# A change to a kernel

A Trainium2 kernel in raw Bass. Each change is traced through the code before it is run; then its result is given, and at the end why.

## The inputs

The reference program's inputs, by name, type and shape:

~~~text
x: float32 [4, 256, 128]
ctx_1024: float32 [4, 512, 128]
mask_1xSxS2_bk1: bool [1, 256, 512]
L0_xattn_Wq: float32 [128, 1024]
L0_xattn_bq: float32 [1024]
L0_xattn_Wk: float32 [128, 1024]
L0_xattn_bk: float32 [1024]
L0_xattn_Wv: float32 [128, 1024]
L0_xattn_bv: float32 [1024]
L0_xattn_Wo: float32 [1024, 128]
L0_xattn_bo: float32 [128]
L0_ffn_w_gate: float32 [128, 8]
L0_ffn_b_gate: float32 [8]
L0_ffn_W1: float32 [8, 128, 512]
L0_ffn_b1: float32 [8, 512]
L0_ffn_W2: float32 [8, 512, 128]
L0_ffn_b2: float32 [8, 128]
~~~

## The kernel

This version passes the check below. Parts that the changes do not touch are left out, as marked.

~~~python
from contextlib import ExitStack
import concourse.bass as bass
from concourse import mybir
from concourse.alu_op_type import AluOpType as ALU
ACT = mybir.ActivationFunctionType
AX = mybir.AxisListType
F32 = mybir.dt.float32
BF16 = mybir.dt.bfloat16
I32 = mybir.dt.int32
U8 = mybir.dt.uint8
P = 128
BANK = 512
# ... lines 13 to 16 left out
def xattn_moe(nc, x, ctx_in, mask, Wq, bq, Wk, bk, Wv, bv, Wo, bo,
              w_gate, b_gate, W1, b1, W2, b2, out):
    B, S, D = x.shape
    SK = ctx_in.shape[1]
    HD = Wq.shape[1]
    DH = 64
    H = HD // DH
    E = w_gate.shape[1]
    F = W1.shape[2]
    QT = S // P
    NT = B * QT
    N = NT * P
    FT = HD // P
    HC = F // P
    SCALE = DH ** -0.5
    MEAN, RSTD, PROB, INDEX = D, D + 1, D + 2, D + 3
# ... lines 33 to 38 stand in the diff
            return stack.enter_context(nc.sbuf_tensor(name, shape, dt))
        def sem(name):
            return stack.enter_context(nc.semaphore(name))
        banks = [stack.enter_context(nc.psum_tensor(f"bank{i}", [P, BANK], F32)) for i in range(8)]
        score_bank = [[banks[0], banks[1]], [banks[2], banks[3]]]
# ... lines 44 to 49 stand in the diff
        ctx_all = sb("ctx_all", [P, SK // P, D])
        wq_sb = sb("wq_sb", [P, HD])
        wk_sb = sb("wk_sb", [P, HD])
# ... lines 53 to 55 left out
        NB = 3 * FT + E * HC
        bias_rows = sb("bias_rows", [NB, P])
        wg_sb = sb("wg_sb", [P, E])
# ... lines 59 to 62 left out
        ident = sb("ident", [P, P])
        ident_bf = sb("ident_bf", [P, P], BF16)
        ones = sb("ones", [P, P])
        ones_bf = sb("ones_bf", [P, P], BF16)
        before = sb("before", [P, P], BF16)
# ... lines 68 to 75 left out
        mean_var = sb("mean_var", [P, NT, nc.vector.BN_AGGR_DIM])
        var_eps = sb("var_eps", [P, NT])
        rstd = sb("rstd", [P, NT])
        normed = sb("normed", [P, NT, D])
        normed_T = sb("normed_T", [P, N])
        x_bo = sb("x_bo", [P, NT, D])
        bias_T = sb("bias_T", [P, NB])
        bq_scaled = sb("bq_scaled", [P, FT])
        row_min = sb("row_min", [P, QT])
        far_min = sb("far_min", [P, 1])
        blown = sb("blown", [P, QT])
        dead_row = sb("dead_row", [P, QT])
        short_flag = sb("short_flag", [1, 1], I32)
        mask_bias = sb("mask_bias", [P, QT, BANK], BF16)
        ctx_T = sb("ctx_T", [P, BANK])
        q_T = sb("q_T", [P, 2, FT, S])
        zero_padded = sb("zero_padded", [P, FT * 2 * SK])
# ... lines 93 to 95 left out
        VO_BLOCKS = H * SK // P
        vo = sb("vo", [P, VO_BLOCKS, D])
        neg_max = sb("neg_max", [P, 2, 2, 8])
        row_sum = sb("row_sum", [P, 2, 2, 8])
        inv_sum = sb("inv_sum", [P, 2, 2, 8])
        probs = sb("probs", [P, 2, 2, BANK])
        probs_T = sb("probs_T", [P, 2, BANK])
# ... lines 103 to 107 left out
        normed2 = sb("normed2", [P, QT, D])
        normed2_T = sb("normed2_T", [P, S])
        logits = sb("logits", [P, QT, E])
# ... lines 111 to 116 left out
        onehot = sb("onehot", [P, QT, E], BF16)
        seen = sb("seen", [P, E], BF16)
        ranks = sb("ranks", [P, QT, E])
        rank = sb("rank", [P, QT])
        row_of = sb("row_of", [P, NT], I32)
        counts = sb("counts", [1, E])
# ... lines 123 to 145 left out
        regions = nc.dram_tensor("regions", [(E + 1) * N, ROW], F32).ap()
        x_loaded, mask_loaded, tail_loaded, biases_loaded = map(sem, ("x_loaded", "mask_loaded", "tail_loaded", "biases_loaded"))
        wq_loaded, wk_loaded, wv_loaded, wo_loaded, bo_loaded = map(sem, ("wq_loaded", "wk_loaded", "wv_loaded", "wo_loaded", "bo_loaded"))
# ... lines 149 to 155 stand in the diff
        var2_ready, rstd2_ready, h_ready = sem("var2_ready"), sem("rstd2_ready"), sem("h_ready")
        router_filled, router_drained = sem("router_filled"), sem("router_drained")
        gate_max_ready, gate_sum_ready = sem("gate_max_ready"), sem("gate_sum_ready")
        onehot_ready, seen_ready, rows_ready, table_ready = map(sem, ("onehot_ready", "seen_ready", "rows_ready", "table_ready"))
        regions_cleared, scattered = sem("regions_cleared"), sem("scattered")
        tile_loaded = [sem(f"tile_loaded{i}") for i in range(TILES)]
        slot_ready, turned, turn_drained = sem("slot_ready"), sem("turned"), sem("turn_drained")
        staged, hid_filled, relu_done = sem("staged"), sem("hid_filled"), sem("relu_done")
        y_filled, plus_ready, result_ready, result_scattered = map(sem, ("y_filled", "plus_ready", "result_ready", "result_scattered"))
        tokens_ready = sem("tokens_ready")
        def semaphores(name):
            return {signal: sem(f"{name}_{signal}") for signal in (
                "ctx_loaded", "mask_ready", "filled", "drained", "odd_drained", "scored", "max_ready",
                "exp_done", "inv_ready", "normalised", "turn_filled", "turn_drained", "out_filled", "dve_done")}
# ... lines 170 to 174 left out
        def number(W, b, j, g):
            return (b * QT + j) * groups(W) + g
        def steps(W):
            rotation = [work_bank, turn_bank[0], turn_bank[1]]
            turn = 0
            def rotating(stages):
                nonlocal turn
# ... lines 182 to 233 stand in the diff
                    if b == B - 1:
                        yield "rank", b - 1
                    yield "out", held
                    if b < B - 1:
                        yield "ln2", b
                    held = None
# ... lines 240 to 247 left out
        def _(sp):
# ... lines 249 to 269 left out
            with sp.If(flag == 0):
                for b in range(B):
                    if b:
                        sp.wait_ge(full["drained"], work_until(SK, ("ctx", b - 1)))
                    sp.dma_start(ctx_all[:], ctx_in[b].rearrange("(t p) d -> p t d", p=P)).then_inc(full["ctx_loaded"], 16)
            sp.wait_ge(table_ready, 1)
            sp.wait_ge(scattered, 16 * NT)
# ... lines 277 to 280 left out
        def _(pool):
            pool.memset(ident[:], 0.0).then_inc(cleared, 1)
            pool.memset(ones[:], 1.0).then_inc(consts_made, 1)
            pool.memset(minus_half[:], -0.5).then_inc(consts_made, 1)
# ... lines 285 to 295 stand in the diff
            pool.memset(empty_row[:, :, INDEX], float(N)).then_inc(more_consts, 1)
            pool.iota(falling[:], [[0, QT], [-1, E]], base=E, channel_multiplier=0,
                      allow_small_or_imprecise_dtypes=True).then_inc(more_consts, 1)
# ... lines 299 to 306 left out
            pool.memset(seen[:], 0.0).then_inc(more_consts, 1)
# ... lines 308 to 314 left out
            pool.tensor_tensor(x_bo[:], x_tok[:].rearrange("p b j d -> p (b j) d"), bo_wide[:].to_broadcast([P, NT, D]),
                               ALU.add).then_inc(x_bo_ready, 1)
# ... lines 317 to 326 left out
            def attention(W, signals):
                HB = heads_a_bank(W)
                for j in range(QT):
                    hidden_keys = mask_u8[:, j, SK - W:SK].unsqueeze(1).to_broadcast([P, HB, W])
                    last = pool.tensor_scalar(mask_bias[:, j, :].rearrange("p (h w) -> p h w", w=W),
# ... lines 332 to 338 stand in the diff
                        inv = inv_sum[:, n % 2, r, 0:HB].unsqueeze(2).to_broadcast([P, HB, W])
                        pool.tensor_tensor(p, p, inv, ALU.mult).then_inc(signals["normalised"], 1)
                    elif kind == "ln2":
# ... lines 342 to 344 left out
            pool.wait_ge(flag_ready, 1)
# ... lines 346 to 375 left out
        def _(act):
            act.dma_start(bias_rows[0:FT, :], bq.rearrange("(m p) -> m p", p=P)).then_inc(biases_loaded, 16)
            act.dma_start(bias_rows[FT:2 * FT, :], bk.rearrange("(m p) -> m p", p=P)).then_inc(biases_loaded, 16)
            act.dma_start(bias_rows[2 * FT:3 * FT, :], bv.rearrange("(m p) -> m p", p=P)).then_inc(biases_loaded, 16)
# ... lines 380 to 385 stand in the diff
                    last = act.activation(exps[:, j, :], logits[:, j, :], ACT.Exp, bias=gate_neg_max[:, j:j + 1],
                                          accum_out=gate_sum[:, j:j + 1])
                last.then_inc(gate_sum_ready, 1)
            def attention(W, signals):
                HB = heads_a_bank(W)
                width = SK if W == SK else B * W
                def exponentials(n, r):
                    act.wait_ge(signals["max_ready"], 2 * n + r + 1)
                    if n >= 2:
                        act.wait_ge(signals["turn_filled"], 2 * (n - 2) + r + 1)
                    for i in range(HB):
                        c = slice(i * W, (i + 1) * W)
                        last = act.activation(probs[:, n % 2, r, c], score_bank[n % 2][r][:, c], ACT.Exp,
                                              bias=neg_max[:, n % 2, r, i:i + 1],
                                              accum_out=row_sum[:, n % 2, r, i:i + 1])
# ... lines 401 to 407 stand in the diff
                            to, from_ = kv_full[DH:P, stage[1], 1, :], bank[DH:P, :]
                        else:
                            to = (k_short if stage[0] == "k" else v_short)[DH:P, stage[1] + i, :, 1, :]
                            from_ = bank[DH:P, i * width:(i + 1) * width].rearrange("p (b k) -> p b k", b=B)
# ... lines 412 to 441 stand in the diff
            flag = act.value_load(short_flag[0:1, 0:1], min_val=0, max_val=1)
            with act.If(flag == 1):
                attention(TAIL, short)
# ... lines 445 to 447 left out
            def turned_rows(i):
                act.wait_ge(turned, i + 1)
                act.activation(rows_T[:, i * P:(i + 1) * P], banks[4 + i % 2][:, 0:P], ACT.Copy).then_inc(turn_drained, 1)
            def relu(i):
# ... lines 452 to 454 left out
                for c in range(HC):
                    act.activation(hidden[:, i % 2, c * P:(c + 1) * P], banks[i % 2][:, c * P:(c + 1) * P], ACT.Relu,
                                   bias=b1_stage[:, i % 3, c:c + 1]).then_inc(relu_done, 1)
# ... lines 458 to 465 left out
                relu_tile(i)
            for i in range(NT, TILES):
                with act.If(used > i):
# ... lines 469 to 491 stand in the diff
                if b == 0:
                    pe.wait_ge(more_consts, 10)
                pe.wait_ge(onehot_ready, b + 1)
# ... lines 495 to 501 stand in the diff
                    last = pe.matmul(ranked, ones_bf[:], seen[:], start=False, stop=True)
                last.then_inc(router_filled, 1)
            def attention(W, signals):
                HB = heads_a_bank(W)
# ... lines 506 to 508 left out
                count_at = {}
                def claim(bank, *reads):
                    for signal, value in free_when.get(id(bank), ()):
                        pe.wait_ge(signal, value)
                    free_when[id(bank)] = reads
                def work(stage, bank):
# ... lines 515 to 517 left out
                    kv = stage[0] in ("k", "v")
                    odd += kv
                    claim(bank, (signals["drained"], count), *([(signals["odd_drained"], odd)] if kv else []))
                    if stage[0] == "ctx":
                        if W == SK:
                            pe.wait_ge(signals["ctx_loaded"], 16 * (stage[1] + 1))
# ... lines 524 to 529 left out
                    elif kv:
                        weights = wk_sb if stage[0] == "k" else wv_sb
                        if stage[1] == 0:
                            pe.wait_ge(wk_loaded if stage[0] == "k" else wv_loaded, 16)
                            pe.wait_ge(signals["drained"], max(n for s, n in count_at.items() if s[0] == "ctx"))
                        for i in range(BANK // width):
# ... lines 536 to 554 stand in the diff
                            pe.wait_ge(signals["drained"], max(n for s, n in count_at.items() if s[0] == "v"))
                            pe.wait_ge(signals["odd_drained"], odd)
                            if b == 0:
                                pe.wait_ge(wo_loaded, 16)
                        for k in range(4):
                            blk = c * 4 + k
                            if W == SK:
                                h, t = blk // (SK // P), blk % (SK // P)
                                m, values = h // 2, kv_full[:, h // 2, h % 2, t * P:(t + 1) * P]
                            else:
                                m, values = blk, v_short[:, blk, b, :, :].rearrange("p r k -> p (r k)")
                            last = pe.matmul(bank[:, k * D:(k + 1) * D], values, wo_sb[:, m, :], start=True, stop=True)
                    last.then_inc(signals["filled"], 1)
# ... lines 568 to 576 stand in the diff
                        if n >= 2:
                            pe.wait_ge(signals["exp_done"], 2 * (n - 2) + r + 1)
                        pe.matmul(bank[:], ident_bf[:], mask_bias[:, j, :], start=True, stop=False, skip_group_check=True)
# ... lines 580 to 589 left out
                        last.then_inc(signals["scored"], 1)
                def turn(b, j, g, r):
# ... lines 592 to 599 left out
                def output(b, j, g):
# ... lines 601 to 604 left out
                            pe.wait_ge(signals["drained"], count_at["vo", b, 2 * groups(W) - 1])
                    base = 0 if W == SK else (b % 2) * 8
                    for r in range(2):
                        pe.wait_ge(signals["turn_drained"], turns - 1 + r)
# ... lines 609 to 613 left out
                    last.then_inc(signals["out_filled"], 1)
                for kind, at, *rest in steps(W):
# ... lines 616 to 618 left out
                        score(*at)
                    elif kind == "turn":
                        turn(*at, rest[0])
# ... lines 622 to 634 stand in the diff
            with pe.If(flag == 1):
# ... lines 636 to 649 stand in the diff
                pe.wait_ge(slot_ready, i + 1)
                pe.transpose(banks[4 + i % 2][:, 0:P], slot_normed[:, i, :], ident[:]).then_inc(turned, 1)
            def hidden_tile(i):
                if i + 1 < TILES:
                    turn_rows(i + 1)
                pe.wait_ge(turn_drained, i + 1)
# ... lines 656 to 691 left out
        def _(dve):
            def chained(signal):
                links = 0
                def after(instruction):
                    nonlocal links
                    links += 1
                    instruction.then_inc(signal, 1)
# ... lines 699 to 705 stand in the diff
                last = dve.bn_stats(stats[:, t, :], x_flat[:, t, :])
            after(last)
            for t in range(NT):
                last = dve.bn_aggr(mean_var[:, t, :], stats[:, t, :])
            after(last)
# ... lines 711 to 722 stand in the diff
                    last = dve.bn_stats(stats2[:, j, :], token_rows[:, QT * b + j, 0:D])
                return last
            def second_aggregate():
# ... lines 726 to 728 left out
            def second_variance():
                dve.tensor_scalar(var_eps2[:], mean_var2[:, :, 1], EPS, None, ALU.add).then_inc(var2_ready, 1)
            def second_normalise(b):
                dve.wait_ge(rstd2_ready, b + 1)
                if b:
                    dve.wait_ge(router_filled, 3 * (b - 1) + 1)
                for j in range(QT):
                    last = dve.tensor_scalar(normed2[:, j, :], token_rows[:, QT * b + j, 0:D], mean_var2[:, j, 0:1],
                                             rstd2[:, j:j + 1], ALU.subtract, ALU.mult)
# ... lines 738 to 745 stand in the diff
                if b == 0:
# ... lines 747 to 753 stand in the diff
                dve.wait_ge(gate_max_ready, b + 1)
                after(dve.tensor_tensor(below_max[:], logits[:], wide(gate_neg_max[:]), ALU.add))
# ... lines 756 to 758 left out
                dve.tensor_tensor(onehot[:], falling[:], wide(chosen[:]), ALU.is_equal).then_inc(onehot_ready, 1)
                dve.wait_ge(gate_sum_ready, b + 1)
# ... lines 761 to 767 stand in the diff
                dve.scalar_tensor_tensor(out=row_of[:, QT * b:QT * (b + 1)], in0=chosen[:], scalar=float(N), in1=rank[:],
                                         op0=ALU.mult, op1=ALU.add).then_inc(rows_ready, 1)
                after(dve.tensor_tensor(seen[:], seen[:], onehot[:, 0, :], ALU.add))
                dve.tensor_tensor(seen[:], seen[:], onehot[:, 1, :], ALU.add).then_inc(seen_ready, 1)
            def attention(W, signals):
                HB = heads_a_bank(W)
                width = SK if W == SK else B * W
                count = 0
# ... lines 776 to 796 stand in the diff
                        if W == SK:
                            to = kv_full[0:DH, stage[1]:stage[1] + 1, 0, :]
# ... lines 799 to 802 left out
                        if W != SK:
                            from_ = bank[0:DH, :].rearrange("p (m k) -> p m k", k=W)
                            bias = bias_T[0:DH, col:col + many].unsqueeze(2).unsqueeze(3).to_broadcast([DH, many, B, W])
                            to = to.rearrange("p (m b) k -> p m b k", b=B)
# ... lines 807 to 833 stand in the diff
                                              score_bank[n % 2][r][:].rearrange("p (h w) -> p h w", w=W),
                                              AX.X, ALU.max, negate=True).then_inc(signals["max_ready"], 1)
                        if n == 0:
                            after(dve.tensor_reduce(row_min[:], mask_u8[:], AX.X, ALU.min))
# ... lines 838 to 846 stand in the diff
                            if b == 0 and j == 0:
                                dve.wait_ge(x_bo_ready, 1)
                            dve.wait_ge(signals["out_filled"], number(W, *at) + 1)
                            dve.scalar_tensor_tensor(out=token_rows[:, b * QT + j, 0:D], in0=out_bank[:, 0:D],
                                                     scalar=dead_row[:, j:j + 1], in1=x_bo[:, b * QT + j, :],
                                                     op0=ALU.add, op1=ALU.add).then_inc(x1_ready, 1)
                    elif kind == "ln2":
# ... lines 854 to 861 stand in the diff
                        place(at, after)
            dve.wait_ge(flag_ready, 1)
# ... lines 864 to 867 left out
                attention(SK, full)
            after(second_statistics(B - 1))
# ... lines 870 to 879 stand in the diff
            after(dve.tensor_reduce(end_of[:], pairs[:], AX.X, ALU.add))
            after(dve.tensor_tensor(passed[:], tile_index[:], end_of[:].unsqueeze(1).to_broadcast([1, TILES, E]), ALU.is_ge))
# ... lines 882 to 887 left out
            dve.scalar_tensor_tensor(out=first_row[:], in0=first_f[:], scalar=-float(P), in1=row_f[:], op0=ALU.mult,
                                     op1=ALU.add).then_inc(table_ready, 1)
            dve.wait_ge(table_ready, 1)
            dve.wait_ge(experts_loaded, 48)
            def normalise_slots(i):
                dve.wait_ge(tile_loaded[i], 16)
                dve.tensor_scalar(slot_normed[:, i, :], tile_rows[:, i, 0:D], tile_rows[:, i, MEAN:MEAN + 1],
                                  tile_rows[:, i, RSTD:RSTD + 1], ALU.subtract, ALU.mult).then_inc(slot_ready, 1)
# ... lines 896 to 954 left out
~~~

## The check

Each version is built for the chip and then run in the instruction-level simulator with its race detector on. The run must end, and the outputs must be finite and agree with the reference within bounds. A version can fail by a data race, a semaphore race, a deadlock, NaN or inf, wrong values, a read of memory that it has not written, or a refusal by the build. The simulator fills memory that was never written with NaN and refuses most reads of bytes that still belong to an earlier tile. The race detector takes semaphore waits and drains, with what follows from them, as order. Queue order serves between TensorE's matmuls and transposes, except in the row-tile case below; on another engine it does not order a compute instruction's write after an earlier compute instruction's read, whatever the distance. It also counts as data races, when nothing orders them, two engines on one PSUM bank and 32-partition quadrant, reads included; two matmuls from different row tiles of one tiling mode into one bank and quadrant; and two Pool instructions in which different Q7 cores both read or both write the same 16 partitions, the cores being counted from each operand's start partition. A wait on an engine's compute instruction covers its earlier compute instructions. Most reads of SBUF or PSUM bytes last written under another tensor's name are refused, padding included.

## Change 1, to the kernel above

~~~diff
--- before.py
+++ after.py
@@ -33,6 +33,7 @@
     ROW = D + 4
     TILES = NT + E - 1
     SPARE = TILES - NT
+    DVE_ZEROS = FT * SK * 5 // 8
     assert D == P and FT * 2 == H and QT == 2 and F == BANK and SPARE * P <= N
     with ExitStack() as stack:
         def sb(name, shape, dt=F32):
@@ -44,6 +45,11 @@
         turn_bank = [banks[4], banks[5]]
         work_bank = banks[6]
         out_bank = banks[7]
+        normed_bank = out_bank[:, D:D + QT * P]
+        logits_bank, ranks_bank, counts_bank = (out_bank[:, D + QT * P + i * QT * E:D + QT * P + (i + 1) * QT * E]
+                                                for i in range(3))
+        x_bank = turn_bank
+        q0_bank = banks[0:4]
         x_tok = sb("x_tok", [P, B, QT, D])
         mask_u8 = sb("mask_u8", [P, QT, SK], U8)
         ctx_tail = sb("ctx_tail", [P, 2, D])
@@ -149,7 +155,8 @@
         router_loaded, experts_loaded = sem("router_loaded"), sem("experts_loaded")
         cleared, consts_made, more_consts = sem("cleared"), sem("consts_made"), sem("more_consts")
         var_ready, rstd_ready, normed_ready, x_bo_ready = map(sem, ("var_ready", "rstd_ready", "normed_ready", "x_bo_ready"))
-        pre_filled, pre_drained = sem("pre_filled"), sem("pre_drained")
+        bias_filled, bias_ready, flag_filled = sem("bias_filled"), sem("bias_ready"), sem("flag_filled")
+        x_filled, x_drained, q0_filled, q0_drained = map(sem, ("x_filled", "x_drained", "q0_filled", "q0_drained"))
         far_min_ready, flag_ready, zeros_ready = sem("far_min_ready"), sem("flag_ready"), sem("zeros_ready")
         dve_done = sem("dve_done")
         x1_ready = sem("x1_ready")
@@ -182,52 +189,54 @@
                 for stage in stages:
                     yield "work", stage, rotation[turn % 3]
                     turn += 1
-            def single(stages):
-                for stage in stages:
-                    yield "work", stage, work_bank
             keys = [("k", m) for m in range(0, FT, 1 if W == SK else 2)]
             values = [("v", m) for m in range(0, FT, 1 if W == SK else 2)]
             held = None
             for b in range(B):
                 if W == SK:
+                    room = []
                     yield from rotating([("ctx", b)] + values + [("vo", b, c) for c in range(2 * groups(W))] + keys)
-                elif b == 0:
-                    yield from rotating([("ctx", 0)] + keys)
-                if b == 0:
-                    yield from rotating([("x", 0), ("x", 1)])
-                if W == SK or b == 0:
-                    yield from rotating([("q", b, m) for m in range(0, FT, 2)])
+                    if b:
+                        yield from rotating([("q", b, m) for m in range(0, FT, 2)])
+                else:
+                    room = [("vo", b, 0), ("vo", b, 1)] + [("q", b + 1, m) for m in range(0, FT, 2) if b + 1 < B]
+                    if b == 0:
+                        yield from rotating([("ctx", 0)] + keys)
                 for j in range(QT):
                     for g in range(groups(W)):
-                        ahead = W != SK and b + 1 < B
-                        yield "score", (b, j, g)
+                        now = (b, j, g)
+                        yield "score", now
+                        yield "exp", now, 0
                         if W != SK and b == 0 and j == 0:
-                            yield from rotating(values + [("vo", 0, 0), ("vo", 0, 1)])
-                        if g == 0 and j == 0:
-                            if b >= 2:
-                                yield "rank", b - 2
-                            if ahead:
-                                yield from single([("q", b + 1, 0), ("q", b + 1, 2)])
-                        if g == 0 and j == 1:
-                            if b >= 1:
-                                yield "h_T", b - 1
-                            if ahead:
-                                yield from single([("q", b + 1, 6)])
+                            yield from rotating(values[:2])
+                            yield "exp", now, 1
+                            yield from rotating(values[2:])
+                        else:
+                            yield "exp", now, 1
                         if held:
                             yield "turn", held, 0
                             yield "turn", held, 1
-                        if ahead and g == 0:
-                            yield from single([("q", b + 1, 4)] if j == 0 else [("vo", b + 1, 0)])
+                        if g == 0 and j == 0 and b >= 2:
+                            yield "rank", b - 2
+                        if g == 0 and j == 1 and b >= 1:
+                            yield "normalise", b - 1
+                        if room:
+                            yield "work", room.pop(0), work_bank
+                        yield "inverse", now, 0
+                        if g == 0 and j == 1 and b >= 1:
+                            yield "h_T", b - 1
                         if held:
                             yield "out", held
+                        if room:
+                            yield "work", room.pop(0), turn_bank[0]
                         if g == 0 and j == 0 and b >= 1 and W != SK:
                             yield "ln2", b - 1
-                        if g == 0 and j == 1:
-                            if b >= 1:
-                                yield "logits", b - 1
-                            if ahead:
-                                yield from single([("vo", b + 1, 1)])
-                        held = (b, j, g)
+                        if g == 0 and j == 1 and b >= 1:
+                            yield "logits", b - 1
+                        yield "inverse", now, 1
+                        if room:
+                            yield "work", room.pop(0), turn_bank[1]
+                        held = now
                 if W == SK or b == B - 1:
                     yield "turn", held, 0
                     yield "turn", held, 1
@@ -285,11 +294,12 @@
             pool.wait_ge(cleared, 1)
             pool.affine_select(out=ident[:], in_=ident[:], compare_op=ALU.not_equal, fill=1.0, base=0,
                                pattern=[[-1, P]], channel_multiplier=1).then_inc(consts_made, 1)
-            pool.memset(zero_padded[:, FT * SK:2 * FT * SK], 0.0).then_inc(zeros_ready, 1)
+            pool.memset(zero_padded[:, 0:FT * SK], 0.0).then_inc(zeros_ready, 1)
+            pool.memset(zero_padded[:, FT * SK + DVE_ZEROS:2 * FT * SK], 0.0).then_inc(zeros_ready, 1)
             pool.wait_ge(consts_made, 3)
-            pool.tensor_copy(ident_bf[:], ident[:]).then_inc(consts_made, 1)
             pool.wait_ge(var_ready, 1)
             pool.tensor_tensor(rstd[:], var_eps[:], minus_half[:], ALU.pow).then_inc(rstd_ready, 1)
+            pool.tensor_copy(ident_bf[:], ident[:]).then_inc(consts_made, 1)
             pool.memset(empty_row[:], 0.0).then_inc(cleared, 1)
             pool.memset(ones_bf[:], 1.0).then_inc(more_consts, 1)
             pool.wait_ge(cleared, 2)
@@ -332,7 +342,7 @@
                                               hidden_keys, MASKED, None, ALU.mult)
                 last.then_inc(signals["mask_ready"], 1)
                 for kind, at, *rest in steps(W):
-                    if kind == "turn":
+                    if kind == "inverse":
                         n, r = number(W, *at), rest[0]
                         pool.wait_ge(signals["inv_ready"], 2 * n + r + 1)
                         p = probs[:, n % 2, r, :].rearrange("p (h w) -> p h w", w=W)
@@ -380,6 +390,9 @@
             act.dma_start(bias_rows[3 * FT:NB, :], b1.rearrange("e (c p) -> (e c) p", p=P)).then_inc(biases_loaded, 16)
             act.dma_start(wq_sb[:], Wq).then_inc(wq_loaded, 16)
             act.dma_start(bo_wide[:], bo.partition_broadcast(P).unsqueeze(1)).then_inc(bo_loaded, 16)
+            for i in range(2):
+                act.wait_ge(x_filled, i + 1)
+                act.activation(normed_T[:, i * BANK:(i + 1) * BANK], x_bank[i][:], ACT.Copy).then_inc(x_drained, 1)
             def gate_sums(b):
                 act.wait_ge(gate_max_ready, b + 1)
                 for j in range(QT):
@@ -401,7 +414,7 @@
                     last.then_inc(signals["exp_done"], 1)
                 def odd_heads(stage, bank, count):
                     act.wait_ge(signals["filled"], count)
-                    act.wait_ge(zeros_ready, 2)
+                    act.wait_ge(zeros_ready, 3)
                     col = (FT if stage[0] == "k" else 2 * FT) + stage[1]
                     for i in range(BANK // width):
                         if W == SK:
@@ -412,30 +425,13 @@
                         last = act.activation(to, from_, ACT.Identity, bias=bias_T[DH:P, col + i:col + i + 1])
                     last.then_inc(signals["odd_drained"], 1)
                 count = 0
-                second = None
                 for kind, at, *rest in steps(W):
                     if kind == "work":
                         count += 1
-                        if at[0] in "kv" and at[0] != "vo":
-                            if second is not None:
-                                exponentials(second, 1)
-                                second = None
+                        if at[0] in ("k", "v"):
                             odd_heads(at, rest[0], count)
-                    elif kind == "score":
-                        if second is not None:
-                            exponentials(second, 1)
-                        second = number(W, *at)
-                        exponentials(second, 0)
-                    elif kind == "turn":
-                        n, r = number(W, *at), rest[0]
-                        if second == n:
-                            exponentials(second, 1)
-                            second = None
-                        act.wait_ge(signals["turn_filled"], 2 * n + r + 1)
-                        act.activation(probs_T[:, r, :], turn_bank[r][:], ACT.Copy).then_inc(signals["turn_drained"], 1)
-                        if r == 1 and second is not None:
-                            exponentials(second, 1)
-                            second = None
+                    elif kind == "exp":
+                        exponentials(number(W, *at), rest[0])
                     elif kind == "logits":
                         gate_sums(at)
             act.wait_ge(flag_ready, 1)
@@ -469,23 +465,38 @@
                     relu_tile(i)
         @block.tensor
         def _(pe):
-            pe.wait_ge(consts_made, 4)
+            def queries(bank, b, m0):
+                for m in range(m0, m0 + 2):
+                    last = pe.matmul(bank[:, (m - m0) * S:(m - m0 + 1) * S], wq_sb[:, m * P:(m + 1) * P],
+                                     normed_T[:, b * S:(b + 1) * S], start=True, stop=True)
+                return last
+            pe.wait_ge(consts_made, 3)
             pe.wait_ge(biases_loaded, 64)
-            pe.transpose(banks[0][:, 0:NB], bias_rows[:], ident[0:NB, 0:NB]).then_inc(pre_filled, 1)
+            pe.transpose(work_bank[:, 0:NB], bias_rows[:], ident[0:NB, 0:NB]).then_inc(bias_filled, 1)
+            for i in range(2):
+                pe.wait_ge(normed_ready, i + 1)
+                for t in range(4):
+                    last = pe.transpose(x_bank[i][:, t * P:(t + 1) * P], normed[:, i * 4 + t, :], ident[:])
+                last.then_inc(x_filled, 1)
             pe.wait_ge(far_min_ready, 1)
-            pe.matmul(banks[1][0:1, 0:1], far_min[:], ones[:, 0:1], start=True, stop=True).then_inc(pre_filled, 1)
-            pe.wait_ge(pre_drained, 1)
+            pe.matmul(out_bank[0:1, 0:1], far_min[:], ones[:, 0:1], start=True, stop=True).then_inc(flag_filled, 1)
+            pe.wait_ge(wq_loaded, 16)
+            for i in range(FT // 2):
+                pe.wait_ge(x_drained, 1)
+                queries(q0_bank[i], 0, 2 * i).then_inc(q0_filled, 1)
+            pe.wait_ge(x_drained, 2)
+            pe.wait_ge(bias_ready, 1)
             def transpose_rows(b):
                 pe.wait_ge(h_ready, b + 1)
                 for j in range(QT):
-                    last = pe.transpose(work_bank[:, j * P:(j + 1) * P], normed2[:, j, :], ident[:])
+                    last = pe.transpose(normed_bank[:, j * P:(j + 1) * P], normed2[:, j, :], ident[:])
                 last.then_inc(router_filled, 1)
             def gate_logits(b):
                 if b == 0:
                     pe.wait_ge(router_loaded, 32)
                 pe.wait_ge(router_drained, 3 * b + 1)
                 for j in range(QT):
-                    last = pe.matmul(work_bank[:, j * E:(j + 1) * E], normed2_T[:, j * P:(j + 1) * P], wg_sb[:],
+                    last = pe.matmul(logits_bank[:, j * E:(j + 1) * E], normed2_T[:, j * P:(j + 1) * P], wg_sb[:],
                                      start=True, stop=True)
                 last.then_inc(router_filled, 1)
             def expert_ranks(b):
@@ -495,7 +506,7 @@
                 if b:
                     pe.wait_ge(seen_ready, b)
                 for j in range(QT):
-                    ranked = work_bank[:, j * E:(j + 1) * E]
+                    ranked = ranks_bank[:, j * E:(j + 1) * E]
                     pe.matmul(ranked, before[:], onehot[:, j, :], start=True, stop=False)
                     for i in range(j):
                         pe.matmul(ranked, ones_bf[:], onehot[:, i, :], start=False, stop=False)
@@ -536,19 +547,8 @@
                             m = stage[1] + i
                             last = pe.matmul(bank[:, i * width:(i + 1) * width], weights[:, m * P:(m + 1) * P],
                                              ctx_T[:, 0:width], start=True, stop=True)
-                    elif stage[0] == "x":
-                        if stage[1] == 0:
-                            pe.wait_ge(normed_ready, 1)
-                        for t in range(4):
-                            last = pe.transpose(bank[:, t * P:(t + 1) * P], normed[:, stage[1] * 4 + t, :], ident[:])
                     elif stage[0] == "q":
-                        _, b, m0 = stage
-                        if b == 0 and m0 == 0:
-                            pe.wait_ge(wq_loaded, 16)
-                            pe.wait_ge(signals["drained"], count_at["x", 1])
-                        for m in range(m0, m0 + 2):
-                            last = pe.matmul(bank[:, (m - m0) * S:(m - m0 + 1) * S], wq_sb[:, m * P:(m + 1) * P],
-                                             normed_T[:, b * S:(b + 1) * S], start=True, stop=True)
+                        last = queries(bank, *stage[1:])
                     else:
                         _, b, c = stage
                         if c == 0:
@@ -568,9 +568,12 @@
                 def score(b, j, g):
                     n = number(W, b, j, g)
                     if n == 0:
+                        pe.wait_ge(consts_made, 4)
                         pe.wait_ge(signals["mask_ready"], 1)
                     if g == 0 and j == 0:
-                        pe.wait_ge(signals["drained"], count_at["q", b, FT - 2])
+                        if b == 0:
+                            pe.wait_ge(q0_drained, FT // 2)
+                        pe.wait_ge(signals["drained"], max(n for s, n in count_at.items() if s[0] == "k" or s[:2] == ("q", b)))
                         pe.wait_ge(signals["odd_drained"], odd)
                     for r in range(2):
                         bank = score_bank[n % 2][r]
@@ -622,13 +625,10 @@
                     elif kind == "out":
                         output(*at)
                     elif kind == "h_T":
-                        claim(work_bank, (router_drained, 3 * at + 1))
                         transpose_rows(at)
                     elif kind == "logits":
-                        claim(work_bank, (router_drained, 3 * at + 2))
                         gate_logits(at)
                     elif kind == "rank":
-                        claim(work_bank, (router_drained, 3 * at + 3))
                         expert_ranks(at)
             pe.wait_ge(flag_ready, 1)
             flag = pe.value_load(short_flag[0:1, 0:1], min_val=0, max_val=1)
@@ -636,14 +636,11 @@
                 attention(TAIL, short)
             with pe.Else():
                 attention(SK, full)
-            pe.wait_ge(router_drained, 3 * (B - 1))
             transpose_rows(B - 1)
             gate_logits(B - 1)
-            pe.wait_ge(router_drained, 3 * (B - 1) + 2)
             expert_ranks(B - 1)
-            pe.wait_ge(router_drained, 3 * B)
             pe.wait_ge(seen_ready, B)
-            pe.matmul(work_bank[0:1, 0:E], ones_bf[:, 0:1], seen[:], start=True, stop=True).then_inc(router_filled, 1)
+            pe.matmul(counts_bank[0:1, 0:E], ones_bf[:, 0:1], seen[:], start=True, stop=True).then_inc(router_filled, 1)
             def turn_rows(i):
                 if i >= 2:
                     pe.wait_ge(turn_drained, i - 1)
@@ -699,7 +696,7 @@
                     dve.wait_ge(signal, links)
                 return after
             after = chained(dve_done)
-            dve.memset(zero_padded[:, 0:FT * SK], 0.0).then_inc(zeros_ready, 1)
+            dve.memset(zero_padded[:, FT * SK:FT * SK + DVE_ZEROS], 0.0).then_inc(zeros_ready, 1)
             x_flat = x_tok[:].rearrange("p b j d -> p (b j) d")
             dve.wait_ge(x_loaded, 16)
             for t in range(NT):
@@ -711,12 +708,26 @@
             dve.tensor_scalar(var_eps[:], mean_var[:, :, 1], EPS, None, ALU.add).then_inc(var_ready, 1)
             dve.wait_ge(mask_loaded, 16)
             dve.tensor_reduce(far_min[:], mask_u8[:, :, 0:SK - TAIL], AX.XY, ALU.min).then_inc(far_min_ready, 1)
-            dve.wait_ge(pre_filled, 1)
-            dve.tensor_copy(bias_T[:], banks[0][:, 0:NB]).then_inc(pre_drained, 1)
-            dve.wait_ge(pre_filled, 2)
-            dve.tensor_scalar(short_flag[:], banks[1][0:1, 0:1], float(P), None, ALU.is_equal).then_inc(flag_ready, 1)
-            dve.wait_ge(pre_drained, 1)
-            dve.tensor_scalar(bq_scaled[:], bias_T[:, 0:FT], SCALE, None, ALU.mult).then_inc(pre_drained, 1)
+            dve.wait_ge(bias_filled, 1)
+            dve.tensor_copy(bias_T[:], work_bank[:, 0:NB]).then_inc(bias_ready, 1)
+            dve.wait_ge(rstd_ready, 1)
+            for t in range(NT):
+                last = dve.tensor_scalar(normed[:, t, :], x_flat[:, t, :], mean_var[:, t, 0:1], rstd[:, t:t + 1],
+                                         ALU.subtract, ALU.mult)
+                if t % 4 == 3:
+                    last.then_inc(normed_ready, 1)
+            dve.wait_ge(bias_ready, 1)
+            dve.tensor_scalar(bq_scaled[:], bias_T[:, 0:FT], SCALE, None, ALU.mult).then_inc(bias_ready, 1)
+            dve.wait_ge(flag_filled, 1)
+            dve.tensor_scalar(short_flag[:], out_bank[0:1, 0:1], float(P), None, ALU.is_equal).then_inc(flag_ready, 1)
+            def drain_queries(bank, b, m):
+                bias = bq_scaled[:, m:m + 2].unsqueeze(2).to_broadcast([P, 2, S])
+                return dve.scalar_tensor_tensor(out=q_T[:, b % 2, m:m + 2, :], in0=bank[:].rearrange("p (m s) -> p m s", s=S),
+                                                scalar=SCALE, in1=bias, op0=ALU.mult, op1=ALU.add)
+            dve.wait_ge(bias_ready, 2)
+            for i in range(FT // 2):
+                dve.wait_ge(q0_filled, i + 1)
+                drain_queries(q0_bank[i], 0, 2 * i).then_inc(q0_drained, 1)
             def second_statistics(b):
                 for j in range(QT):
                     dve.wait_ge(x1_ready, QT * b + j + 1)
@@ -738,8 +749,9 @@
                 last.then_inc(h_ready, 1)
                 dve.tensor_copy(token_rows[:, QT * b:QT * (b + 1), MEAN], mean_var2[:, :, 0])
                 dve.tensor_copy(token_rows[:, QT * b:QT * (b + 1), RSTD], rstd2[:])
+            def drain_normed(b):
                 dve.wait_ge(router_filled, 3 * b + 1)
-                dve.tensor_copy(normed2_T[:], work_bank[:, 0:S]).then_inc(router_drained, 1)
+                dve.tensor_copy(normed2_T[:], normed_bank).then_inc(router_drained, 1)
             def wide(column):
                 return column.unsqueeze(2).to_broadcast([P, QT, E])
             def choose(b, after):
@@ -747,7 +759,7 @@
                     dve.wait_ge(more_consts, 10)
                     dve.wait_ge(router_loaded, 32)
                 dve.wait_ge(router_filled, 3 * b + 2)
-                dve.tensor_tensor(logits[:], work_bank[:, 0:QT * E].rearrange("p (j e) -> p j e", e=E),
+                dve.tensor_tensor(logits[:], logits_bank.rearrange("p (j e) -> p j e", e=E),
                                   bg_wide[:].to_broadcast([P, QT, E]), ALU.add).then_inc(router_drained, 1)
                 dve.wait_ge(router_drained, 3 * b + 2)
                 dve.tensor_reduce(gate_neg_max[:], logits[:], AX.X, ALU.max, negate=True).then_inc(gate_max_ready, 1)
@@ -761,7 +773,7 @@
                 after(dve.reciprocal(token_rows[:, QT * b:QT * (b + 1), PROB], gate_sum[:]))
             def place(b, after):
                 dve.wait_ge(router_filled, 3 * b + 3)
-                dve.tensor_tensor(ranks[:], work_bank[:, 0:QT * E].rearrange("p (j e) -> p j e", e=E), onehot[:],
+                dve.tensor_tensor(ranks[:], ranks_bank.rearrange("p (j e) -> p j e", e=E), onehot[:],
                                   ALU.mult).then_inc(router_drained, 1)
                 dve.wait_ge(router_drained, 3 * b + 3)
                 after(dve.tensor_reduce(rank[:], ranks[:], AX.X, ALU.add))
@@ -776,21 +788,13 @@
                 after = chained(signals["dve_done"])
                 def work(stage, bank):
                     nonlocal count
-                    if stage == ("x", 0):
-                        dve.wait_ge(rstd_ready, 1)
-                        for t in range(NT):
-                            last = dve.tensor_scalar(normed[:, t, :], x_flat[:, t, :], mean_var[:, t, 0:1], rstd[:, t:t + 1],
-                                                     ALU.subtract, ALU.mult)
-                        last.then_inc(normed_ready, 1)
                     count += 1
                     dve.wait_ge(signals["filled"], count)
                     if stage[0] == "ctx":
                         last = dve.tensor_copy(ctx_T[:, 0:width], bank[:, 0:width])
-                    elif stage[0] == "x":
-                        last = dve.tensor_copy(normed_T[:, stage[1] * BANK:(stage[1] + 1) * BANK], bank[:])
                     elif stage[0] in ("k", "v"):
                         if count == 2:
-                            dve.wait_ge(zeros_ready, 2)
+                            dve.wait_ge(zeros_ready, 3)
                         many = BANK // width
                         col = (FT if stage[0] == "k" else 2 * FT) + stage[1]
                         bias = bias_T[0:DH, col:col + many].unsqueeze(2).to_broadcast([DH, many, width])
@@ -807,27 +811,18 @@
                             from_ = from_.rearrange("p (m b) k -> p m b k", b=B)
                         last = dve.tensor_tensor(to, from_, bias, ALU.add)
                     elif stage[0] == "q":
-                        _, b, m = stage
-                        bias = bq_scaled[:, m:m + 2].unsqueeze(2).to_broadcast([P, 2, S])
-                        last = dve.scalar_tensor_tensor(out=q_T[:, b % 2, m:m + 2, :], in0=bank[:].rearrange("p (m s) -> p m s", s=S),
-                                                        scalar=SCALE, in1=bias, op0=ALU.mult, op1=ALU.add)
+                        last = drain_queries(bank, *stage[1:])
                     else:
                         _, b, c = stage
                         base = (0 if W == SK else (b % 2) * 8) + c * 4
                         last = dve.tensor_copy(vo[:, base:base + 4, :], bank[:].rearrange("p (k d) -> p k d", d=D))
                     last.then_inc(signals["drained"], 1)
-                def inverse(n):
-                    for r in range(2):
-                        dve.wait_ge(signals["exp_done"], 2 * n + r + 1)
-                        dve.reciprocal(inv_sum[:, n % 2, r, 0:HB], row_sum[:, n % 2, r, 0:HB]).then_inc(signals["inv_ready"], 1)
-                held = None
+                turns = 0
                 for kind, at, *rest in steps(W):
                     if kind == "work":
                         work(at, rest[0])
                     elif kind == "score":
-                        if held is not None:
-                            inverse(held)
-                        n = held = number(W, *at)
+                        n = number(W, *at)
                         for r in range(2):
                             dve.wait_ge(signals["scored"], 2 * n + r + 1)
                             dve.tensor_reduce(neg_max[:, n % 2, r, 0:HB],
@@ -838,9 +833,13 @@
                             after(dve.tensor_scalar(blown[:], row_min[:], HUGE, HUGE, ALU.mult, ALU.mult))
                             after(dve.tensor_tensor(dead_row[:], blown[:], blown[:], ALU.subtract))
                     elif kind == "turn":
-                        if held == number(W, *at):
-                            inverse(held)
-                            held = None
+                        turns += 1
+                        dve.wait_ge(signals["turn_filled"], turns)
+                        dve.tensor_copy(probs_T[:, rest[0], :], turn_bank[rest[0]][:]).then_inc(signals["turn_drained"], 1)
+                    elif kind == "inverse":
+                        n, r = number(W, *at), rest[0]
+                        dve.wait_ge(signals["exp_done"], 2 * n + r + 1)
+                        dve.reciprocal(inv_sum[:, n % 2, r, 0:HB], row_sum[:, n % 2, r, 0:HB]).then_inc(signals["inv_ready"], 1)
                     elif kind == "out":
                         b, j, g = at
                         if g == groups(W) - 1:
@@ -854,8 +853,10 @@
                         after(second_statistics(at))
                         after(second_aggregate())
                         second_variance()
+                    elif kind == "normalise":
+                        second_normalise(at)
                     elif kind == "h_T":
-                        second_normalise(at)
+                        drain_normed(at)
                     elif kind == "logits":
                         choose(at, after)
                     elif kind == "rank":
@@ -870,10 +871,11 @@
             after(second_aggregate())
             second_variance()
             second_normalise(B - 1)
+            drain_normed(B - 1)
             choose(B - 1, after)
             place(B - 1, after)
             dve.wait_ge(router_filled, 3 * B + 1)
-            after(dve.tensor_copy(counts[:], work_bank[0:1, 0:E]))
+            after(dve.tensor_copy(counts[:], counts_bank[0:1, 0:E]))
             after(dve.tensor_tensor(pairs[:], counts[:].unsqueeze(2).to_broadcast([1, E, E]), thresholds[:], ALU.is_gt))
             after(dve.tensor_reduce(tiles_of[:], pairs[:], AX.X, ALU.add))
             after(dve.tensor_tensor(pairs[:], tiles_of[:].unsqueeze(1).to_broadcast([1, E, E]), upto[:], ALU.mult))
~~~

### Trace

1. The diff hunk by hunk.
   - Constants: `DVE_ZEROS`.
   - Bank aliases: `normed_bank`, `logits_bank`, `ranks_bank` and `counts_bank` are column ranges of `out_bank` (`banks[7]`). `x_bank` is banks 4 and 5, `q0_bank` banks 0 to 3.
   - Semaphores: `pre_*` is replaced by `bias_*`, `flag_filled`, `x_*`, `q0_*`.
   - `steps`: x and first q stages leave it; new kinds `exp`, `inverse`, `normalise`; `room` work goes on `work_bank` and the turn banks.
   - Pool: zeroing split, `ident_bf` moved later, probability scaling moved from `turn` to `inverse`.
   - ACT: normed_T evacuation in the prologue; exponentials by step; the turn copy goes to DVE.
   - PE: prologue transposes and queries; router writes go to `out_bank`; three `claim(work_bank, (router_drained, ...))` calls and the tail's `router_drained` waits are removed.
   - DVE: new prologue; `drain_normed` split off `second_normalise`; turn copies and `inverse` by step; reads follow the new bank names.

2. Shapes of the aliases. D = 128 and QT * P = 256, so `normed_bank` is columns 128:384. The three small ones are 2E columns each from 384, 6E in all, and legal while E ≤ 21. `out_bank[:, 0:D]` stays the attention output. All lie in one 2 KiB bank and, except counts, on all four quadrants. Disjoint columns do not help between engines: the Trainium skill's PSUM page says that a different address in the same bank and quadrant still collides.

3. Zeroing. Pool clears 0:FT*SK and FT*SK+DVE_ZEROS to the end; DVE clears the range between. Three increments, and ACT and DVE both wait `zeros_ready, 3`, the full total. Every column is covered once.

4. Does moving `ident_bf` leave PE reading it early? Its increment is `consts_made` 4, and `score` now has `pe.wait_ge(consts_made, 4)` at n == 0. The prologue needs only `ident` and `ones`, covered by 3. All four increments come from Pool. No gap there.

5. Prologue, bank by bank. Bias: PE writes `work_bank`, DVE waits `bias_filled` 1, copies, signals `bias_ready` 1, and PE waits that before attention. x: ACT waits `x_filled`, reads banks 4 and 5, and PE waits `x_drained` 2 before attention. Flag: PE writes `out_bank[0:1, 0:1]`, DVE reads it and signals `flag_ready`, on which PE waits. q0: PE writes banks 0 to 3, DVE reads, and the first score waits `q0_drained, FT // 2`. The bank hand-overs are ordered.

6. Could the prologue lock up? DVE waits `bias_filled` (needs only Pool constants and DMAs), then `rstd_ready` (Pool, after DVE's earlier `var_ready`), then produces `normed_ready` 1 and 2. PE's x transposes follow, then the flag, then q0 behind ACT's `x_drained`. DVE's `flag_filled` wait comes after `normed_ready`, so no cycle appears.

7. The attention steps, W = TAIL. For (0,0,0): score, exp 0, two values, exp 1, the rest, work, inverse 0, work, inverse 1. The next score is followed by `turn held`, whose Pool scaling came with the previous iteration's `inverse`. All engines walk the same generator, and exp n ≥ 2 waits `turn_filled` for n-2, filled one iteration before. No circular wait shows in the printed lines.

8. Now `out_bank` with router work, first trip: b = 1, j = 1, g = 0, held = (1,0,last). The order is score, exp, exp, turn 0, turn 1, `normalise` 0, work, `inverse` 0, `h_T` 0, `out` held, work, `logits` 0. Is PE's transposing write safe against the earlier DVE read of the output columns? `pe.wait_ge(h_ready, b + 1)` waits for DVE's `second_normalise(0)`, issued after the x1 reads; a wait on an engine's compute instruction covers its earlier compute instructions. Closed by that line.

9. The next pair: DVE reads `dve.tensor_copy(normed2_T[:], normed_bank)` after `router_filled` 1, signalling `router_drained` 1. PE's very next step is `output(*at)`, whose matmuls end in `last.then_inc(signals["out_filled"], 1)` and whose result DVE reads as `out_bank[:, 0:D]`. What holds that PE write until the copy is done?
   - `pe.wait_ge(signals["turn_drained"], turns - 1 + r)`: with one group per row, turns = 6, values 5 and 6. DVE makes both at `turn`, before `normalise`; they are met before PE passed `h_ready`.
   - `drained` for the vo stages: also earlier on DVE.
   - `router_drained, 3 * b + 1` is waited on only in `gate_logits`, which PE reaches after `out`.
   - Output lines 601 to 604 and 609 to 613 are left out. An `x1_ready` wait to free the output columns would concern DVE reads before this copy; `x1_ready` for the current row comes after the copy and after `out_filled`, so it cannot be awaited before the write.
   - The `claim` calls naming `router_drained` are deleted, so `free_when` gets no such entry from the loop.
   So the DVE read and PE write share bank 7, all quadrants, with no printed order.

10. Was it safe before? `normed2` went through `work_bank`, a different bank from the output, so these two accesses did not meet. The move itself brings the conflict.

11. The same trip again: DVE's `out` reads `out_bank[:, 0:D]` after `out_filled`; PE goes on to `gate_logits(0)`, which waits `router_drained` 1 and, first time, `router_loaded`. `router_drained` 1 precedes the `out` read on DVE, so the logits matmul into bank 7 is unordered with that read. The intervening turn-bank work claims only that bank's earlier readers.

12. At (2,0,0): `rank` 0 is followed by work and `out`. DVE's `place` reads `ranks_bank` after its turn copies, while PE's output waits for those turn copies but not for `place`. A third unordered pair of the same kind. For W = SK the sequence `h_T`, `out` stands likewise, so either branch meets the first.

13. Tail: transposes wait `h_ready` B, logits wait `router_drained`, ranks wait `onehot_ready` (after the logits read), counts wait `seen_ready` B (after `place`). These are ordered despite the removed waits.

14. Weighing. Values may well be right, since the columns are disjoint, but the detector counts two engines on one bank and quadrant, and between these engines ordering here comes only from semaphores. The first conflict forecast is PE's output matmul against DVE's `drain_normed` copy in bank 7 at b = 1, j = 1, certain by the printed waits unless an unseen line orders it. No lock-up or build refusal is expected before it.

Verdict before the run: it fails with a data race (chance of passing: 8 in 100).

### Result

The version failed with a data race.

~~~text
PsumBankConflict: PSUM bank conflict (core 0): DVE READ(bank7) and the earlier PE WRITE(bank7) both use PSUM bank 7, partitions 0-31, and nothing orders them: the earlier instruction is PE instruction #154 and engine DVE is only synchronized with PE instructions through #146.
Prior Instruction I-2062 :  PE Matmult out=[dt.float32@bank7_set:[[512, 128], [1, 128]]] in=[dt.float32@vo_set+1920:[[8192, 128], [1, 128]], dt.float32@probs_T_set+896:[[1024, 128], [1, 128]]] start_tensor_calc=False stop_tensor_calc=True tile_size=(128, 128) tile_position=(0, 0)  update:S[short_out_filled]++1
Current Instruction I-6047 : DVE TensorCopy wait:S[router_filled]>=1 out=[dt.float32@normed2_T_set:[[256, 128], [1, 256]]] in=[dt.float32@bank7_set+128:[[512, 128], [1, 256]]]  update:S[router_drained]++1
~~~

## Trying a fix

Step 9 found it: PE #154, the `short_out_filled` matmul, meets DVE's bank7 copy awaiting `router_filled` 1; DVE's order reaches only #146. Steps 11 and 12 name siblings. Every PE write must await earlier reads; router starts must also leave unfinished multi-group output sums alone.

~~~diff
--- before.py
+++ after.py
@@ -224,8 +224,8 @@
                             yield "work", room.pop(0), work_bank
                         yield "inverse", now, 0
+                        if held:
+                            yield "out", held
                         if g == 0 and j == 1 and b >= 1:
                             yield "h_T", b - 1
-                        if held:
-                            yield "out", held
                         if room:
                             yield "work", room.pop(0), turn_bank[0]
@@ -241,7 +241,7 @@
                     yield "turn", held, 0
                     yield "turn", held, 1
+                    yield "out", held
                     if b == B - 1:
                         yield "rank", b - 1
-                    yield "out", held
                     if b < B - 1:
                         yield "ln2", b
@@ -616,4 +616,10 @@
                                              vo[:, base + (g * 2 + r) * 4 + k, :], start=first, stop=final)
                     last.then_inc(signals["out_filled"], 1)
+                routed = evacuated = 0
+                def reuse_out_bank():
+                    if routed:
+                        pe.wait_ge(router_drained, routed)
+                    if evacuated:
+                        pe.wait_ge(x1_ready, evacuated)
                 for kind, at, *rest in steps(W):
                     if kind == "work":
@@ -624,11 +630,19 @@
                         turn(*at, rest[0])
                     elif kind == "out":
+                        reuse_out_bank()
                         output(*at)
+                        evacuated += int(at[2] == groups(W) - 1)
                     elif kind == "h_T":
+                        reuse_out_bank()
                         transpose_rows(at)
+                        routed += 1
                     elif kind == "logits":
+                        reuse_out_bank()
                         gate_logits(at)
+                        routed += 1
                     elif kind == "rank":
+                        reuse_out_bank()
                         expert_ranks(at)
+                        routed += 1
             pe.wait_ge(flag_ready, 1)
             flag = pe.value_load(short_flag[0:1, 0:1], min_val=0, max_val=1)
~~~

Each attention write to bank 7 now waits for every bank-7 read of earlier steps: `router_drained` counts router reads, `x1_ready` finished rows. Moving `h_T` and the last `rank` behind `out` keeps their starts out of a row still accumulating over groups. Both engines walk the same steps, so no cycle is expected. The chief risk is a second fault in left-out lines or elsewhere in the large change; passing is likelier than not. Chance of passing: 77 in 100.

The patched version passed the check.

The run confirms that the patched version passes the check; it was not run on a chip. The patch cures the fault, keeping router data in `out_bank`. `h_T` now follows `out`, and attention's bank-7 writes wait for earlier reads. The `router_drained` wait before `gate_logits` repeats its own. Moving `h_T` and the last `rank` rests on a guess at how the output's `first` is set, which is left out, and at the start flag of the `h_T` transposes, which is not printed; the move is untested alone. Returning router results to `work_bank`, under the removed `claim` calls, was another way.

## Why change 1 failed

The rule is the checker's (two engines on one PSUM bank and quadrant with no order between them), and the Trainium skill's PSUM page supports it: disjoint columns of a bank still collide. The kernel before the change kept router results in `work_bank`, under `claim(work_bank, (router_drained, ...))`, away from the attention output. On a chip, TensorE writing while VectorE reads raises `PSUM_COLLISION` and spoils data if the two overlap (not run).

The trace in hindsight. Step 9 decided it: it named the copy, the output matmul and the missing wait. Step 14's reason for right values, disjoint columns, is not enough in the W = SK branch. There DVE reads `out_bank` only after a row's last group, so the output likely accumulates over the groups (its `start=first` stands in the patch, but how `first` is set is left out). The failing version puts `h_T`, and at b = B - 1 the last `rank`, before the last output of a row. By the PSUM page a matmul with `start=True` clears the accumulate bits of the whole bank in the quadrants it writes. The message does not concern that branch, and no run showed this fault.

Step 7's list for (0,0,0) lacks the `room` work on `turn_bank[1]` after `inverse` 1, which does not change the verdict. Steps 7 and 9 leaned on left-out lines of `turn` and `output`; the result settles that no unseen wait orders the pair of step 9. The further pairs of steps 11 and 12 follow from the printed waits but were not reported by a run. The patched version orders them as well: `router_drained` before an output, `x1_ready` before a router write. Step 8's `h_ready` wait no longer covers the read of the row just output, because `h_T` now follows `out`; the `x1_ready` wait takes its place.

To carry over. When results are moved to spare columns of a PSUM bank that another stage writes, check by bank and quadrant that any two accesses by different engines are ordered, reads included, and look at which waits went with the removed `claim` calls. Check too that no `start=True` matmul falls inside an accumulation still open in that bank and quadrant.
